# A change to a kernel

A Trainium2 kernel in raw Bass. Each change is traced through the code before it is run; then its result is given, and at the end why.

## The inputs

From the reference program:

~~~python
kernel_name = 'mk_flamingo_gated_d1_seqx_r8_94e512'
~~~

The reference program's inputs, by name, type and shape:

~~~text
x: float32 [16, 128, 128]
ctx_768: float32 [16, 120, 96]
g_xattn: float32 [1]
g_ffn: float32 [1]
L0_xattn_ln1_g: float32 [128]
L0_xattn_ln1_b: float32 [128]
L0_xattn_ln2_g: float32 [96]
L0_xattn_ln2_b: float32 [96]
L0_xattn_Wq: float32 [128, 128]
L0_xattn_bq: float32 [128]
L0_xattn_Wk: float32 [96, 128]
L0_xattn_bk: float32 [128]
L0_xattn_Wv: float32 [96, 128]
L0_xattn_bv: float32 [128]
L0_xattn_Wo: float32 [128, 128]
L0_xattn_bo: float32 [128]
L0_ffn_wqkv: float32 [2, 128, 1536]
L0_ffn_q_scale: float32 [2, 64]
L0_ffn_k_scale: float32 [2, 64]
L0_ffn_wo: float32 [2, 512, 128]
L0_ffn_ln_g: float32 [2, 128]
L0_ffn_ln_b: float32 [2, 128]
L0_ffn_w1: float32 [2, 128, 682]
L0_ffn_b1: float32 [2, 682]
L0_ffn_w2: float32 [2, 341, 128]
L0_ffn_b2: float32 [2, 128]
~~~

## The kernel

This version passes the check below. Parts that the changes do not touch are left out, as marked.

~~~python
from contextlib import ExitStack
import numpy as np
import concourse.bass as bass
from concourse import mybir
F32 = mybir.dt.float32
F32R = mybir.dt.float32r
ALU = mybir.AluOpType
ACT = mybir.ActivationFunctionType
AX = mybir.AxisListType
B, N, D = 16, 128, 128
NC, DC = 120, 96
HEADS, DH, W = 8, 64, 64
INNER = HEADS * DH
PAIRS = HEADS // 2
DEPTH = 2
HID = int(D * 4 * 2 / 3)
CH = [(0, 128), (128, 128), (256, HID - 256)]
GB = 4
NG = B // GB
EPS = 1e-5
FAR = 1e30
LN_SCALE = 2.0 ** 16
LN_BACK = 8.0 * float(np.log(2.0))
def tables():
    half = np.arange(0, DH, 2, dtype=np.float32)
    inv = (np.float32(1.0) / np.power(np.float32(10000.0), half / np.float32(DH))).astype(np.float32)
    t = np.arange(N, dtype=np.float32)
    fr = (t[:, None] * inv[None, :]).astype(np.float32)
    fr = np.concatenate([fr, fr], -1)
    base = ((half + np.float32(0.4 * DH)) / np.float32(1.4 * DH)).astype(np.float32)
    power = ((t - N // 2) / np.float32(W // 2)).astype(np.float32)
    sc = np.power(base[None, :].astype(np.float64), power[:, None])
# ... lines 33 to 42 left out
def build(nc, x, ctx_768, g_xattn, g_ffn, ln1_g, ln1_b, ln2_g, ln2_b, Wq, bq, Wk, bk, Wv, bv, Wo, bo,
          wqkv, q_scale, k_scale, wo, ln_g, ln_b, w1, b1, w2, b2, rot, mask, ident, out):
    ctx = ExitStack()
    with ctx:
        def sb(name, shape, dt=F32):
            return ctx.enter_context(nc.sbuf_tensor(name, shape, dt))
        def sem(name):
            return ctx.enter_context(nc.semaphore(name))
        def sem2(name):
            return [sem(name + "0"), sem(name + "1")]
        def sb2(name, shape, dt=F32):
            return [sb(name + "0", shape, dt), sb(name + "1", shape, dt)]
        shared = sb("shared", [128, 6 * 2 * INNER])
        class Carve:
            def __init__(self):
                self.at = 0
            def __call__(self, parts, *shape):
                size = int(np.prod(shape))
                v = shared[0:parts, self.at:self.at + size]
                self.at += size
                assert self.at <= shared.shape[1]
                return v.rearrange("p (a b) -> p a b", a=shape[0]) if len(shape) == 2 else v
        idn = sb("idn", [128, 128])
        msk = sb("msk", [128, N])
        rott = sb("rott", [128, 4, DH])
# ... lines 68 to 77 left out
        gates = sb("gates", [128, 2])
        tg = sb("tg", [128, 2])
        wqkv_raw = sb("wqkv_raw", [D, DEPTH, 3 * INNER])
        wo_raw = sb("wo_raw", [128, DEPTH, PAIRS, D])
        w1_raw = sb("w1_raw", [D, DEPTH, 2 * HID])
        w2_raw = sb("w2_raw", [128, DEPTH, 3, D])
        lgb = sb("lgb", [128, 3, DEPTH])
        b1_raw = sb("b1_raw", [128, DEPTH, 6])
        b1_all = sb("b1_all", [128, DEPTH, 6])
        qks = sb("qks", [128, DEPTH, 2, DH])
        ctab = sb("ctab", [128, DEPTH, 2, DH])
        stab = sb("stab", [128, DEPTH, 2, DH])
        w1g = sb("w1g", [D, DEPTH, 2 * HID])
        xt = sb("xt", [N, B, D])
        ct = sb("ct", [NC, B, DC])
        xs = sb("xs", [D, B, N + 1])
        hn = sb("hn", [D, B, N])
        bst = sb("bst", [128, GB, 6])
        cst = sb("cst", [128, GB, 6])
        mv, cmv = sb("mv", [128, GB, 2]), sb("cmv", [128, GB, 2])
        lnv, lnc, r1, rc = (sb(n, [128, GB]) for n in ("lnv", "lnc", "r1", "rc"))
        bst2, mv2 = sb("bst2", [128, GB, 6]), sb("mv2", [128, GB, 2])
        lnv2, r2 = sb("lnv2", [128, GB]), sb("r2", [128, GB])
        cut = Carve()
        zx, zc = cut(N, GB, D), cut(NC, GB, DC)
        x1T, c1T = cut(D, GB * N), cut(DC, GB, NC)
        xqT, xkT, xv = cut(D, GB, N), cut(D, GB, NC), cut(NC, GB, D)
        xp, xpT, xcT = cut(N, GB, NC), cut(NC, GB, N), cut(D, GB, N)
        nmx = sb("nmx", [128, GB])
        nmb = sb("nmb", [128, GB])
        xsum = sb("xsum", [128, GB])
        xri = sb("xri", [128, GB])
        xrt = sb("xrt", [128, GB])
        sqr = sb2("sqr", [N, 2 * INNER])
        ss, ssc, lns, rr = (sb2(n, [N, 2 * HEADS]) for n in ("ss", "ssc", "lns", "rr"))
        cut = Carve()
        (cs0, sn0), (cs1, sn1) = ([cut(N, 2 * INNER) for _ in range(2)] for _ in range(2))
        cs, sn = (cs0, cs1), (sn0, sn1)
        qT, kT = sb2("qT", [128, PAIRS, N]), sb2("kT", [128, PAIRS, N])
        vv = sb2("vv", [N, INNER])
        pp = [sb(f"pp{k}", [128, 2, PAIRS, 128]) for k in range(2)]
        zo = pp[1][:, 0, :, :]
        nm, psum_, pri = (sb2(n, [128, HEADS]) for n in ("nm", "psum_", "pri"))
        pT = [sb(f"pT{k}", [128, 2, PAIRS, 128]) for k in range(2)]
        oT = sb2("oT", [128, PAIRS, N])
        dsq, lnl, rstd = (sb(n, [D, N]) for n in ("dsq", "lnl", "rstd"))
        gl = sb("gl", [128, 3, 512])
        uu = [sb(f"uu{k}", [128, 3, 512]) for k in range(2)]
        cut = Carve()
        stg = [cut(D, GB, N) for _ in range(2)]
        ot = [cut(N, GB, D) for _ in range(NG)]
        ps = ctx.enter_context(nc.psum_tensor("ps", [128, 8, 512], F32))
        QB, KB, VB, TQ, TK, SA, SB, OB = range(8)
        FB = 6
        Y, DEV, VAR = slice(0, N), slice(N, 2 * N), slice(2 * N, 3 * N)
        block = ctx.enter_context(nc.Block())
        ld_x0, ld_c0, ld_x1, ld_x, ld_c, ld_w, ld_small, ld_b1, ld_st, ld_gate, ld_cols, ld_b, ld_bg, ld_wqkv = (
            sem(n) for n in ("ld_x0", "ld_c0", "ld_x1", "ld_x", "ld_c", "ld_w", "ld_small", "ld_b1", "ld_st", "ld_gate",
                             "ld_cols", "ld_b", "ld_bg", "ld_wqkv"))
        cst_v = sem("cst_v")
        cst_g = sem("cst_g")
        tanh_done = sem("tanh_done")
        tab_done = sem("tab_done")
        b1_ps, b1_done = sem("b1_ps"), sem("b1_done")
        xbias = sem("xbias")
        x_st, x_rs, x_z, x_zT, x_1T, x_c1T = (sem(n) for n in ("x_st", "x_rs", "x_z", "x_zT", "x_1T", "x_c1T"))
        x_q_ps, x_k_ps, x_v_ps, x_q, x_k, x_v = (sem(n) for n in ("x_q_ps", "x_k_ps", "x_v_ps", "x_q", "x_k", "x_v"))
        x_s, x_nm, x_p, x_ri, x_pT_ps, x_pT, x_c_ps, x_c, x_y_ps = (
            sem(n) for n in ("x_s", "x_nm", "x_p", "x_ri", "x_pT_ps", "x_pT", "x_c_ps", "x_c", "x_y_ps"))
        x_res, x_st2, x_rs2, x_z2, x_T2, x_out = (sem(n) for n in ("x_res", "x_st2", "x_rs2", "x_z2", "x_T2", "x_out"))
        layer_w1 = sem("layer_w1")
        q_ps, k_ps, v_ps = (sem(n) for n in ("q_ps", "k_ps", "v_ps"))
        sqq_done, sqk_done, sq_sum, ss_ready, ln_done, r_ready = (
            sem(n) for n in ("sqq_done", "sqk_done", "sq_sum", "ss_ready", "ln_done", "r_ready"))
        tq_done, tk_done, aq_done, ak_done, mk_done = (sem(n) for n in ("tq_done", "tk_done", "aq_done", "ak_done", "mk_done"))
        qT_ps, kT_ps, qT_ready, kT_ready, v_ready = (sem(n) for n in ("qT_ps", "kT_ps", "qT_ready", "kT_ready", "v_ready"))
        s_ps = sem("s_ps")
        nm_done, p_done, ri_ready, pn_ready, pt_ps, pt_ready = (
            sem2(n) for n in ("nm_done", "p_done", "ri_ready", "pn_ready", "pt_ps", "pt_ready"))
        o_ps, oT_ready, y_ps, x_upd = (sem(n) for n in ("o_ps", "oT_ready", "y_ps", "x_upd"))
        m_ps, d2_ready, var_ps, lnl_done, rstd_ready, hn_ready = (
            sem(n) for n in ("m_ps", "d2_ready", "var_ps", "lnl_done", "rstd_ready", "hn_ready"))
        cen_ok = sem("cen_ok")
        g_ps, gl_ready, u_ready, f_acc = (
            [sem(f"{n}{c}") for c in range(3)] for n in ("g_ps", "gl_ready", "u_ready", "f_acc"))
        f_ps, f_upd = sem("f_ps"), sem("f_upd")
        st_ready, st_T, ot_ready = (sem2(n) for n in ("st_ready", "st_T", "ot_ready"))
        stored = sem("stored")
        class Batch:
            def __init__(self, layer, n):
                self.layer = layer
                self.j = n % 2
                self.b = n
                self.i = layer * B + n
                self.end = (layer + 1) * B
        def pipeline(eng, layer, step, first=-2, before={}):
            for n in range(first, B + 2):
                before.get(n, lambda: None)()
                step(lambda d: Batch(layer, n + d), lambda d: 0 <= n + d < B)
        def groups(eng, first, both, last):
            first(0)
            for g in range(NG - 2):
                both(g, True)
            both(NG - 2, False)
            last(NG - 1)
        def apart(carrier, s, value, k):
            if carrier is nc.gpsimd:
                carrier.wait_ge(s, value)
                carrier.tensor_tensor(mark_g[:], ones[:, 0:1], ones[:, 1:2], ALU.mult)
            else:
                carrier.wait_ge(s, value)
                carrier.memset(mark_v[:, k:k + 1], 0.0)
        def h_of(b):
            return xs[:, bass.ds(b, 1), 0:N].rearrange("p o n -> p (o n)")
        def halves(t, b, nb):
            return t[0:64, bass.ds(b, nb), 0:N], t[64:128, bass.ds(b, nb), 1:N + 1]
        @block.sync
        def _(sp):
            sp.dma_start(xt[:, 0:GB, :], x[0:GB].rearrange("b n d -> n b d")).then_inc(ld_x0, 16)
            sp.dma_start(gates[:, 0:1], g_xattn.rearrange("(o d) -> o d", o=1).partition_broadcast(128)).then_inc(ld_gate, 16)
            sp.dma_start(gates[:, 1:2], g_ffn.rearrange("(o d) -> o d", o=1).partition_broadcast(128)).then_inc(ld_gate, 16)
            sp.dma_start(idn[:], ident).then_inc(ld_st, 16)
            sp.dma_start(wq_s[:], Wq).then_inc(ld_st, 16)
            sp.dma_start(wo_s[:], Wo).then_inc(ld_st, 16)
# ... lines 202 to 206 left out
            sp.dma_start(w1_raw[:], w1.rearrange("l d n -> d l n")).then_inc(ld_w, 16)
            for c, (o, m) in enumerate(CH):
                sp.dma_start(w2_raw[0:m, :, c, :], w2[:, o:o + m, :].rearrange("l p n -> p l n")).then_inc(ld_w, 16)
            for k, v in enumerate((ln_g, ln_b, b2)):
                for l in range(DEPTH):
                    sp.dma_start(lgb[:, k, l:l + 1], v[l:l + 1, :].rearrange("o p -> p o")).then_inc(ld_b, 16)
# ... lines 213 to 218 left out
        def _(pool):
# ... lines 220 to 229 left out
            T, C = nc.gpsimd.tensor_tensor, nc.gpsimd.tensor_copy
# ... lines 231 to 234 left out
            def add_bias(g):
                pool.wait_ge(x_z, 2 * GB * g + GB)
                xg = xt[:, g * GB:(g + 1) * GB, :]
                T(xg, xg, bob[:].unsqueeze(1).to_broadcast([128, GB, D]), ALU.add).then_inc(cst_g, 1)
# ... lines 239 to 246 left out
            for l in range(DEPTH):
                for s in range(2):
                    for c, (o, m) in enumerate(CH):
                        pool.dma_start(b1_raw[0:m, l, s * 3 + c:s * 3 + c + 1],
                                       b1[l:l + 1, s * HID + o:s * HID + o + m].rearrange("o p -> p o")).then_inc(ld_b1, 16)
# ... lines 252 to 254 left out
            def normalise(m, a):
                pool.wait_ge(ri_ready[a], m.i + 1)
                T(pp[m.j][:, a, :, :], pp[m.j][:, a, :, :],
                  pri[m.j][:, a * 4:a * 4 + 4].unsqueeze(2).to_broadcast([128, PAIRS, 128]), ALU.mult).then_inc(pn_ready[a], 1)
            def rotate(m, s):
                part = slice(s * INNER, (s + 1) * INNER)
                pool.wait_ge((tq_done, tk_done)[s], m.i + 1)
                T(cs[m.j][:, part], cs[m.j][:, part], sn[m.j][:, part], ALU.add).then_inc((aq_done, ak_done)[s], 1)
            def unit_k(m):
                k = cs[m.j][:, INNER:2 * INNER].rearrange("p (h d) -> p h d", d=DH)
                pool.wait_ge(ak_done, m.i + 1)
                pool.wait_ge(r_ready, m.i + 1)
                T(k, k, rr[m.j][:, HEADS:2 * HEADS].unsqueeze(2).to_broadcast([128, HEADS, DH]), ALU.mult).then_inc(mk_done, 1)
            def clamped(m):
                pool.wait_ge(sq_sum, 2 * m.i + 2)
                nc.gpsimd.tensor_scalar(ssc[m.j][:], ss[m.j][:], 1e-24, None, ALU.max).then_inc(ss_ready, 1)
            def step(at, on):
                if on(0):
                    normalise(at(0), 1)
                if on(2):
                    rotate(at(2), 0)
                    unit_k(at(2))
                if on(1):
                    normalise(at(1), 0)
                if on(3):
                    clamped(at(3))
                    rotate(at(3), 1)
# ... lines 282 to 284 left out
        def _(pe):
            mm, tr = nc.tensor.matmul, nc.tensor.transpose
            pe.wait_ge(ld_c0, 16 * 3)
            pe.wait_ge(ld_st, 16 * 3)
            def qkv(m, part):
                mm(ps[:, part, :], xs[:, m.b, 0:N], wqkv_raw[:, m.layer, part * INNER:(part + 1) * INNER],
                   start=True, stop=True).then_inc((q_ps, k_ps, v_ps)[part], 1)
            def project_q(m):
                if m.b > 0:
                    pe.wait_ge(tq_done, m.i)
                qkv(m, 0)
            def project_k(m):
                if m.b % GB == 0 and m.layer == 0:
                    pe.wait_ge(x_out, 2 * (m.b // GB) + 2)
                elif m.b % GB == 0:
                    pe.wait_ge(f_upd, 2 * ((m.layer - 1) * NG + m.b // GB) + 4)
                if m.b > 0:
                    pe.wait_ge(tk_done, m.i)
                qkv(m, 1)
            def project_v(m):
                if m.b > 0:
                    pe.wait_ge(v_ready, m.i)
                qkv(m, 2)
            def tokens_T(g):
                pe.wait_ge(x_z, 2 * GB * g + GB)
                for i in range(GB):
                    last = tr(ps[:, 0, i * 128:i * 128 + 128], zx[:, i, :], idn[:])
                last.then_inc(x_zT, 1)
            def context_T(g):
                pe.wait_ge(x_z, 2 * GB * g + 2 * GB)
                for i in range(GB):
                    last = tr(ps[0:DC, 1, i * NC:(i + 1) * NC], zc[:, i, :], idn[0:NC, 0:NC])
                last.then_inc(x_zT, 1)
            def q_in(g):
                pe.wait_ge(x_1T, g + 1)
                mm(ps[:, 2, :], wq_s[:], x1T[:], start=True, stop=True).then_inc(x_q_ps, 1)
            def k_in(g):
                pe.wait_ge(x_c1T, g + 1)
                mm(ps[:, 3, 0:GB * NC], wk_s[:], c1T[:].rearrange("p b n -> p (b n)"), start=True, stop=True).then_inc(x_k_ps, 1)
            def v_in(g):
                for i in range(GB):
                    last = mm(ps[0:NC, 4, i * D:(i + 1) * D], c1T[:, i, :], wv_s[:], start=True, stop=True)
                last.then_inc(x_v_ps, 1)
            def scores(g):
                pe.wait_ge(x_q, g + 1)
                pe.wait_ge(x_k, g + 1)
                for i in range(GB):
                    last = mm(ps[:, 5, i * NC:(i + 1) * NC], xqT[:, i, :], xkT[:, i, :], start=True, stop=True)
                last.then_inc(x_s, 1)
            def probs_T(g):
                pe.wait_ge(x_p, GB * g + GB)
                for i in range(GB):
                    last = tr(ps[0:NC, 6, i * N:(i + 1) * N], xp[:, i, :], idn[:])
                last.then_inc(x_pT_ps, 1)
            def mix(g):
                pe.wait_ge(x_pT, g + 1)
                pe.wait_ge(x_v, g + 1)
                for i in range(GB):
                    last = mm(ps[:, 7, i * N:(i + 1) * N], xv[:, i, :], xpT[:, i, :], start=True, stop=True)
                last.then_inc(x_c_ps, 1)
            def project(g):
                pe.wait_ge(x_c, g + 1)
                for i in range(GB):
                    last = mm(ps[:, 7, i * D:(i + 1) * D], xcT[:, i, :], wo_s[:], start=True, stop=True)
                last.then_inc(x_y_ps, 1)
            def out_T(g):
                pe.wait_ge(x_z2, GB * g + GB)
                for i in range(GB):
                    last = tr(ps[:, 7, i * N:(i + 1) * N], zo[:, i, :], idn[:])
                last.then_inc(x_T2, 1)
            def first(g):
                tokens_T(g)
                context_T(g)
                q_in(g)
                k_in(g)
                v_in(g)
                scores(g)
            def both(g, _):
                tokens_T(g + 1)
                probs_T(g)
                context_T(g + 1)
                mix(g)
                q_in(g + 1)
                project(g)
                k_in(g + 1)
                v_in(g + 1)
                scores(g + 1)
                out_T(g)
            def last_group(g):
                probs_T(g)
                pe.wait_ge(ld_wqkv, 16)
                project_k(Batch(0, 0))
                mix(g)
                project(g)
                pe.wait_ge(ld_w, 16 * 5)
                pe.wait_ge(ld_b, 16 * 6)
                pe.wait_ge(cen_ok, 1)
                for l in range(DEPTH):
                    for s in range(2):
                        for c, (o, m) in enumerate(CH):
                            k = l * 6 + s * 3 + c
                            last = mm(ps[0:m, 3, k:k + 1], w1_raw[:, l, s * HID + o:s * HID + o + m], lgb[:, 1, l:l + 1],
                                      start=True, stop=True)
                last.then_inc(b1_ps, 1)
            groups(pe, first, both, last_group)
            def hidden(layer, g, c, halves_=(0, 1)):
                o, m = CH[c]
                hg = hn[:, g * GB:(g + 1) * GB, :].rearrange("p b n -> p (b n)")
                for s in halves_:
                    o2 = s * HID + o
                    last = mm(ps[0:m, 2 * c + s, :], w1g[:, layer, o2:o2 + m], hg, start=True, stop=True)
                if 1 in halves_:
                    last.then_inc(g_ps[c], 1)
            def rows_T(m, s):
                if m.b >= 2:
                    pe.wait_ge(pt_ready[s], m.i - 1)
                pe.wait_ge((aq_done, mk_done)[s], m.i + 1)
                for c in range(PAIRS):
                    last = tr(ps[:, TQ + s, c * 128:(c + 1) * 128],
                              cs[m.j][:, s * INNER + c * 128:s * INNER + (c + 1) * 128], idn[:])
                last.then_inc((qT_ps, kT_ps)[s], 1)
            def scores_(m):
                pe.wait_ge(qT_ready, m.i + 1)
                pe.wait_ge(kT_ready, m.i + 1)
                if m.b > 0:
                    pe.wait_ge(nm_done[0], m.i)
                    pe.wait_ge(nm_done[1], m.i)
                for c in range(PAIRS):
                    for a in range(2):
                        r = slice(a * 64, a * 64 + 64)
                        last = mm(ps[:, SA + a, c * 128:(c + 1) * 128], qT[m.j][r, c, :], kT[m.j][r, c, :], start=True, stop=True)
                last.then_inc(s_ps, 1)
            def weights_T(m, a):
                if m.b + 1 < B:
                    pe.wait_ge((qT_ready, kT_ready)[a], m.i + 2)
                else:
                    pe.wait_ge(pt_ready[a], m.i)
                pe.wait_ge(pn_ready[a], m.i + 1)
                for c in range(PAIRS):
                    last = tr(ps[:, TQ + a, c * 128:(c + 1) * 128], pp[m.j][:, a, c, :], idn[:])
                last.then_inc(pt_ps[a], 1)
            def attend(m):
                if m.b > 0:
                    pe.wait_ge(hn_ready, m.i)
                pe.wait_ge(v_ready, m.i + 1)
                pe.wait_ge(pt_ready[0], m.i + 1)
                pe.wait_ge(pt_ready[1], m.i + 1)
                for c in range(PAIRS):
                    for a in range(2):
                        h = 2 * c + a
                        last = mm(ps[a * 64:a * 64 + 64, OB, c * 128:(c + 1) * 128], vv[m.j][:, h * DH:(h + 1) * DH],
                                  pT[m.j][:, a, c, :], start=True, stop=True)
                last.then_inc(o_ps, 1)
            def out_proj(m):
                pe.wait_ge(oT_ready, m.i + 1)
                for c in range(PAIRS):
                    last = mm(ps[:, OB, Y], wo_raw[:, m.layer, c, :], oT[m.j][:, c, :], start=(c == 0), stop=(c == PAIRS - 1))
                last.then_inc(y_ps, 1)
            def deviation(m):
                pe.wait_ge(x_upd, 2 * m.i + 2)
                mm(ps[:, OB, DEV], cen[:], h_of(m.b), start=True, stop=True).then_inc(m_ps, 1)
            def variance(m):
                pe.wait_ge(d2_ready, m.i + 1)
                mm(ps[:, OB, VAR], ones[:], dsq[:], start=True, stop=True).then_inc(var_ps, 1)
            def step(at, on):
                if on(2):
                    project_v(at(2))
                    rows_T(at(2), 0)
                if on(0):
                    out_proj(at(0))
                if on(2):
                    rows_T(at(2), 1)
                if on(4):
                    project_q(at(4))
                if on(0) and at(0).b == B - 3:
                    m = at(0)
                    pe.wait_ge(layer_w1, m.layer + 1)
                    pe.wait_ge(tk_done, m.end)
                    pe.wait_ge(tq_done, m.end)
                    hidden(m.layer, 0, 0)
                if on(0) and not on(1):
                    hidden(at(0).layer, 0, 1)
                if on(0):
                    deviation(at(0))
                if on(1):
                    weights_T(at(1), 0)
                if on(0) and not on(1):
                    hidden(at(0).layer, 0, 2, [0])
                if on(0):
                    variance(at(0))
                if on(2):
                    scores_(at(2))
                if on(1):
                    weights_T(at(1), 1)
                if on(5):
                    project_k(at(5))
                if on(1):
                    attend(at(1))
            def back(gl_, c):
                o, m = CH[c]
                layer, bank = gl_ // NG, FB + gl_ % 2
                pe.wait_ge(u_ready[c], gl_ + 1)
                if c == 0 and gl_ % NG >= 2:
                    pe.wait_ge(f_upd, 2 * (gl_ - 2) + 4)
                mm(ps[:, bank, :], w2_raw[0:m, layer, c, :], uu[gl_ % 2][0:m, c, :],
                   start=(c == 0), stop=(c == 2)).then_inc(f_acc[c], 1)
            def final_T(g):
                j = g % 2
                pe.wait_ge(st_ready[j], 2 * (g // 2) + 2)
                if g >= 2:
                    pe.wait_ge(ot_ready[j], g // 2)
                for i in range(GB):
                    last = tr(ps[:, j, i * 128:(i + 1) * 128], stg[j][:, i, :], idn[:])
                last.then_inc(st_T[j], 1)
            for layer in range(DEPTH):
                pipeline(pe, layer, step, -4, before={-3: lambda: out_T(NG - 1)} if layer == 0 else {})
                hidden(layer, 0, 2, [1])
                pe.wait_ge(hn_ready, B * (layer + 1))
                for g in range(NG - 1):
                    gl_ = layer * NG + g
                    for c in range(3):
                        pe.wait_ge(u_ready[c], gl_ + 1)
                        hidden(layer, g + 1, c)
                        back(gl_, c)
                gl_ = layer * NG + NG - 1
                back(gl_, 0)
                back(gl_, 1)
                if layer + 1 < DEPTH:
                    project_k(Batch(layer + 1, 0))
                else:
                    final_T(0)
                back(gl_, 2)
# ... lines 517 to 519 left out
        def _(act):
            A = nc.scalar.activation
            for k, (v, n) in enumerate(((ln1_g, D), (ln1_b, D), (ln2_g, DC), (ln2_b, DC), (bq, D), (bk, D))):
                act.dma_start(cols[0:n, k:k + 1], v.rearrange("(p o) -> p o", o=1)).then_inc(ld_cols, 16)
            act.wait_ge(ld_gate, 16 * 2)
# ... lines 525 to 527 left out
            def squares(m, s):
                act.wait_ge((q_ps, k_ps)[s], m.i + 1)
                A(sqr[m.j][:, s * INNER:(s + 1) * INNER], ps[:, s, :], ACT.Square).then_inc((sqq_done, sqk_done)[s], 1)
            def lengths(m):
                act.wait_ge(ss_ready, m.i + 1)
                A(lns[m.j][:], ssc[m.j][:], ACT.Ln, scale=LN_SCALE).then_inc(ln_done, 1)
                act.wait_ge(ln_done, m.i + 1)
                A(rr[m.j][:], lns[m.j][:], ACT.Exp, scale=-0.5, bias=backt[:]).then_inc(r_ready, 1)
            def norms(g):
                act.wait_ge(x_st, 16 * g + 16)
                A(lnv[:], mv[:, :, 1], ACT.Ln, bias=eps2t[:], scale=1.0 + EPS).then_inc(x_rs, 1)
                A(lnc[0:NC, :], cmv[0:NC, :, 1], ACT.Ln, bias=epst[0:NC, :]).then_inc(x_rs, 1)
                act.wait_ge(x_rs, 4 * g + 2)
                A(r1[:], lnv[:], ACT.Exp, scale=-0.5).then_inc(x_rs, 1)
                A(rc[0:NC, :], lnc[0:NC, :], ACT.Exp, scale=-0.5).then_inc(x_rs, 1)
            def q_out(g):
                act.wait_ge(x_q_ps, g + 1)
                A(xqT[:].rearrange("p b n -> p (b n)"), ps[:, 2, :], ACT.Identity, bias=cols[:, 4:5]).then_inc(x_q, 1)
            def exps(g):
                act.wait_ge(x_nm, 2 * g + 2)
                for i in range(GB):
                    A(xp[:, i, :], ps[:, 5, i * NC:(i + 1) * NC], ACT.Exp, bias=nmb[:, i:i + 1], scale=float(D) ** -0.5,
                      accum_out=xsum[:, i:i + 1]).then_inc(x_p, 1)
            def mixed(g):
                act.wait_ge(x_c_ps, g + 1)
                A(xcT[:].rearrange("p b n -> p (b n)"), ps[:, 7, :], ACT.Copy).then_inc(x_c, 1)
            def norm_out(g):
                act.wait_ge(x_st2, 2 * GB * g + 2 * GB)
                A(lnv2[:], mv2[:, :, 1], ACT.Ln, bias=epst[:]).then_inc(x_rs2, 1)
                act.wait_ge(x_rs2, 2 * g + 1)
                A(r2[:], lnv2[:], ACT.Exp, scale=-0.5).then_inc(x_rs2, 1)
            def results(g):
                act.wait_ge(x_T2, g + 1)
                lo, hi = halves(xs, g * GB, GB)
                A(lo, ps[0:64, 7, :].rearrange("p (b n) -> p b n", b=GB), ACT.Copy).then_inc(x_out, 1)
                A(hi, ps[64:128, 7, :].rearrange("p (b n) -> p b n", b=GB), ACT.Copy).then_inc(x_out, 1)
            def probs_T(g):
                act.wait_ge(x_pT_ps, g + 1)
                A(xpT[:].rearrange("p b n -> p (b n)"), ps[0:NC, 6, :], ACT.Copy).then_inc(x_pT, 1)
            def context_affine(g):
                act.wait_ge(x_zT, 2 * g + 2)
                A(c1T[:].rearrange("p b n -> p (b n)"), ps[0:DC, 1, 0:GB * NC], ACT.Identity, scale=cols[0:DC, 2:3],
                  bias=cols[0:DC, 3:4]).then_inc(x_c1T, 1)
            def k_out(g):
                act.wait_ge(x_k_ps, g + 1)
                A(xkT[:].rearrange("p b n -> p (b n)"), ps[:, 3, 0:GB * NC], ACT.Identity, bias=cols[:, 5:6]).then_inc(x_k, 1)
            def first(g):
                norms(g)
                act.wait_ge(ld_cols, 16 * 6)
                context_affine(g)
                q_out(g)
                norms(g + 1)
                k_out(g)
                exps(g)
            def both(g, more):
                probs_T(g)
                context_affine(g + 1)
                mixed(g)
                q_out(g + 1)
                k_out(g + 1)
                if more:
                    norms(g + 2)
                norm_out(g)
                exps(g + 1)
                results(g)
            def last_group(g):
                probs_T(g)
                mixed(g)
                norm_out(g)
            groups(act, first, both, last_group)
            def weights(m, a):
                act.wait_ge(nm_done[a], m.i + 1)
                for c in range(PAIRS):
                    A(pp[m.j][:, a, c, :], pp[m.j][:, a, c, :], ACT.Exp, bias=nm[m.j][:, a * 4 + c:a * 4 + c + 1],
                      scale=-1.0, accum_out=psum_[m.j][:, a * 4 + c:a * 4 + c + 1]).then_inc(p_done[a], 1)
            def weights_out(m, a):
                act.wait_ge(pt_ps[a], m.i + 1)
                A(pT[m.j][:, a, :, :].rearrange("p c n -> p (c n)"), ps[:, TQ + a, :], ACT.Copy).then_inc(pt_ready[a], 1)
            def heads_out(m):
                act.wait_ge(o_ps, m.i + 1)
                A(oT[m.j][:].rearrange("p c n -> p (c n)"), ps[:, OB, :], ACT.Copy).then_inc(oT_ready, 1)
            def q_rows(m):
                act.wait_ge(qT_ps, m.i + 1)
                A(qT[m.j][:].rearrange("p c n -> p (c n)"), ps[:, TQ, :], ACT.Copy).then_inc(qT_ready, 1)
            def dev_square(m):
                act.wait_ge(m_ps, m.i + 1)
                A(dsq[:], ps[:, OB, DEV], ACT.Square).then_inc(d2_ready, 1)
            def dev_rstd(m):
                act.wait_ge(var_ps, m.i + 1)
                A(lnl[:], ps[:, OB, VAR], ACT.Ln, bias=epst[:]).then_inc(lnl_done, 1)
                act.wait_ge(lnl_done, m.i + 1)
                A(rstd[:], lnl[:], ACT.Exp, scale=-0.5).then_inc(rstd_ready, 1)
            def step(at, on):
                if on(1):
                    weights(at(1), 0)
                if on(0):
                    heads_out(at(0))
                if on(1):
                    weights(at(1), 1)
                if on(2):
                    q_rows(at(2))
                if on(4):
                    squares(at(4), 1)
                if on(0):
                    dev_square(at(0))
                if on(3):
                    lengths(at(3))
                if on(0):
                    dev_rstd(at(0))
                if on(1):
                    weights_out(at(1), 0)
                if on(4):
                    squares(at(4), 0)
                if on(1):
                    weights_out(at(1), 1)
            def unshifted(g):
                j = g % 2
                lo, hi = halves(xs, g * GB, GB)
                if g >= 2:
                    act.wait_ge(st_T[j], g // 2)
                act.wait_ge(f_upd, 2 * NG * (DEPTH - 1) + 2 * g + 3)
                A(stg[j][0:64, :, :], lo, ACT.Copy).then_inc(st_ready[j], 1)
                act.wait_ge(f_upd, 2 * NG * (DEPTH - 1) + 2 * g + 4)
                A(stg[j][64:128, :, :], hi, ACT.Copy).then_inc(st_ready[j], 1)
            for layer in range(DEPTH):
                pipeline(act, layer, step, -4, before={-3: lambda: results(NG - 1)} if layer == 0 else {})
                nc.scalar.preload_act_table_set("gelu_and_others")
                def chunk(gl_, c):
                    o, m = CH[c]
                    act.wait_ge(g_ps[c], gl_ + 1)
                    A(gl[0:m, c, :], ps[0:m, 2 * c + 1, :], ACT.Gelu, bias=b1_all[0:m, gl_ // NG, 3 + c:4 + c]).then_inc(gl_ready[c], 1)
# ... lines 659 to 662 left out
                if layer + 1 == DEPTH:
                    unshifted(0)
                else:
                    nc.scalar.preload_act_table_set("natural_log_exp_and_others")
            for g in range(1, NG):
                unshifted(g)
        @block.vector
        def _(dve):
            V = nc.vector
# ... lines 672 to 678 left out
            dve.wait_ge(cst_v, 5)
            V.tensor_tensor(cen[:], idn[:], ones[:], ALU.subtract).then_inc(cen_ok, 1)
            def row(t, b):
                return t[:, bass.ds(b, 1), :].rearrange("p o d -> p (o d)")
            def stats(g):
                for i in range(GB):
                    V.bn_stats(bst[:, i, :], row(xt, g * GB + i)).then_inc(x_st, 1)
                    V.bn_stats(cst[0:NC, i, :], row(ct, g * GB + i)).then_inc(x_st, 1)
                apart(V, x_st, 16 * g + 8, 2)
                for i in range(GB):
                    V.bn_aggr(mv[:, i, :], bst[:, i, :]).then_inc(x_st, 1)
                    V.bn_aggr(cmv[0:NC, i, :], cst[0:NC, i, :]).then_inc(x_st, 1)
            def normed(g):
                dve.wait_ge(x_st, 16 * g + 16)
                dve.wait_ge(x_rs, 4 * g + 4)
                for i in range(GB):
                    V.tensor_scalar(zx[:, i, :], row(xt, g * GB + i), mv[:, i, 0:1], r1[:, i:i + 1],
                                    ALU.subtract, ALU.mult).then_inc(x_z, 1)
                for i in range(GB):
                    V.tensor_scalar(zc[:, i, :], row(ct, g * GB + i), cmv[0:NC, i, 0:1], rc[0:NC, i:i + 1],
                                    ALU.subtract, ALU.mult).then_inc(x_z, 1)
            def affine(g):
                dve.wait_ge(x_zT, 2 * g + 1)
                V.tensor_scalar(x1T[:], ps[:, 0, :], cols[:, 0:1], cols[:, 1:2], ALU.mult, ALU.add).then_inc(x_1T, 1)
            def v_out(g):
                dve.wait_ge(x_v_ps, g + 1)
                V.tensor_tensor(xv[:], ps[0:NC, 4, :].rearrange("p (b d) -> p b d", b=GB),
                                bvb[0:NC, :].unsqueeze(1).to_broadcast([NC, GB, D]), ALU.add).then_inc(x_v, 1)
            def maxima(g):
                dve.wait_ge(x_s, g + 1)
                V.tensor_reduce(nmx[:], ps[:, 5, 0:GB * NC].rearrange("p (b n) -> p b n", b=GB), AX.X, ALU.max).then_inc(x_nm, 1)
                dve.wait_ge(x_nm, 2 * g + 1)
                V.tensor_scalar(nmb[:], nmx[:], -float(D) ** -0.5, None, ALU.mult).then_inc(x_nm, 1)
            def sums(g):
                dve.wait_ge(x_p, GB * g + GB)
                V.reciprocal(xri[:], xsum[:]).then_inc(x_ri, 1)
                dve.wait_ge(x_ri, 2 * g + 1)
                V.tensor_scalar(xrt[:], xri[:], tg[:, 0:1], None, ALU.mult).then_inc(x_ri, 1)
# ... lines 717 to 729 left out
            def stack_in(g):
                dve.wait_ge(x_st2, 2 * GB * g + 2 * GB)
                dve.wait_ge(x_rs2, 2 * g + 2)
                for i in range(GB):
                    V.tensor_scalar(zo[:, i, :], row(xt, g * GB + i), mv2[:, i, 0:1], r2[:, i:i + 1],
                                    ALU.subtract, ALU.mult).then_inc(x_z2, 1)
            def first(g):
                dve.wait_ge(ld_x0, 16)
                dve.wait_ge(ld_c0, 16 * 3)
                stats(g)
                normed(g)
                dve.wait_ge(ld_cols, 16 * 6)
                affine(g)
                dve.wait_ge(ld_x1, 16 * 2)
                stats(g + 1)
                dve.wait_ge(ld_bg, 16 * 2)
                v_out(g)
                maxima(g)
                dve.wait_ge(ld_x, 16)
                dve.wait_ge(ld_c, 16)
            def both(g, more):
                normed(g + 1)
                affine(g + 1)
                sums(g)
                if more:
                    stats(g + 2)
                residual(g)
                v_out(g + 1)
                maxima(g + 1)
                stack_in(g)
            def last_group(g):
                sums(g)
                residual(g)
                stack_in(g)
            groups(dve, first, both, last_group)
            dve.wait_ge(ld_b1, 16 * 12)
            dve.wait_ge(b1_ps, 1)
            for c, (o, m) in enumerate(CH):
                V.tensor_tensor(b1_all[0:m, :, c::3], ps[0:m, 3, 0:12].rearrange("p (l s c) -> p l s c", l=2, s=2)[:, :, :, c],
                                b1_raw[0:m, :, c::3], ALU.add).then_inc(b1_done, 1)
            def heads(t, s):
                return t[:, s * INNER:(s + 1) * INNER].rearrange("p (h d) -> p h d", d=DH)
            def turns(m, s):
                dve.wait_ge((sqq_done, sqk_done)[s], m.i + 1)
                if s == 1 and m.i >= 2:
                    dve.wait_ge(kT_ps, m.i - 1)
                x_, done = ps[:, QB + s, :].rearrange("p (h d) -> p h d", d=DH), (tq_done, tk_done)[s]
                V.tensor_tensor(heads(cs[m.j], s), x_, ctab[:, m.layer, s, :].unsqueeze(1).to_broadcast([128, HEADS, DH]), ALU.mult)
                for u in range(2):
                    o_, i_ = slice(u * 32, u * 32 + 32), slice(32 - u * 32, 64 - u * 32)
                    last = V.tensor_tensor(heads(sn[m.j], s)[:, :, o_], x_[:, :, i_],
                                           stab[:, m.layer, s, o_].unsqueeze(1).to_broadcast([128, HEADS, 32]), ALU.mult)
                last.then_inc(done, 1)
            def squared(m, s):
                dve.wait_ge((sqq_done, sqk_done)[s], m.i + 1)
                V.tensor_reduce(ss[m.j][:, s * HEADS:(s + 1) * HEADS], heads(sqr[m.j], s), AX.X, ALU.add).then_inc(sq_sum, 1)
            def maxima_(m, a):
                dve.wait_ge(r_ready, m.i + 1)
                apart(V, s_ps, m.i + 1, a)
                for c in range(PAIRS):
                    h = 2 * c + a
                    last = V.tensor_tensor_reduce(out=pp[m.j][:, a, c, :], in0=ps[:, SA + a, c * 128:(c + 1) * 128], in1=msk[:],
                                                  scale=rr[m.j][:, h:h + 1], scalar=3e38, op0=ALU.add, op1=ALU.min,
                                                  accum_out=nm[m.j][:, a * 4 + c:a * 4 + c + 1])
                last.then_inc(nm_done[a], 1)
            def inverse(m, a):
                dve.wait_ge(p_done[a], PAIRS * m.i + PAIRS)
                V.reciprocal(pri[m.j][:, a * 4:a * 4 + 4], psum_[m.j][:, a * 4:a * 4 + 4]).then_inc(ri_ready[a], 1)
            def k_rows(m):
                dve.wait_ge(kT_ps, m.i + 1)
                V.tensor_copy(kT[m.j][:].rearrange("p c n -> p (c n)"), ps[:, TK, :]).then_inc(kT_ready, 1)
            def v_rows(m):
                dve.wait_ge(v_ps, m.i + 1)
                V.tensor_copy(vv[m.j][:], ps[:, VB, :]).then_inc(v_ready, 1)
            def attn_residual(m):
                dve.wait_ge(y_ps, m.i + 1)
                for t, q in zip(halves(xs, m.b, 1), (0, 64)):
                    t = t.rearrange("p o n -> p (o n)")
                    V.tensor_tensor(t, ps[q:q + 64, OB, Y], t, ALU.add).then_inc(x_upd, 1)
            def normed_h(m):
                dve.wait_ge(rstd_ready, m.i + 1)
                V.tensor_tensor(hn[:, m.b, :], ps[:, OB, DEV], rstd[:], ALU.mult).then_inc(hn_ready, 1)
            def w1_in(layer):
                V.tensor_scalar(w1g[:, layer, :], w1_raw[:, layer, :], lgb[:, 0, layer:layer + 1], None, ALU.mult).then_inc(layer_w1, 1)
            def step(at, on):
                if on(1):
                    maxima_(at(1), 0)
                    maxima_(at(1), 1)
                if on(3):
                    squared(at(3), 0)
                    squared(at(3), 1)
                elif on(2):
                    w1_in(at(2).layer)
                if on(1):
                    inverse(at(1), 0)
                if on(3):
                    turns(at(3), 0)
                if on(0):
                    attn_residual(at(0))
                if on(2):
                    k_rows(at(2))
                if on(1):
                    inverse(at(1), 1)
                if on(2):
                    v_rows(at(2))
                if on(4):
                    turns(at(4), 1)
                if on(0):
                    normed_h(at(0))
            dve.wait_ge(ld_small, 16 * 4)
            dve.wait_ge(tab_done, 6)
            def result(g):
                j = g % 2
                dve.wait_ge(st_T[j], g // 2 + 1)
                V.scalar_tensor_tensor(out=ot[g][:].rearrange("p b n -> p (b n)"), in0=ps[:, j, :], scalar=tg[:, 1:2],
                                       in1=xt[:, g * GB:(g + 1) * GB, :].rearrange("p b n -> p (b n)"),
                                       op0=ALU.mult, op1=ALU.add).then_inc(ot_ready[j], 1)
            for layer in range(DEPTH):
                pipeline(dve, layer, step, -4)
                def gate(gl_, c):
                    o, m = CH[c]
                    dve.wait_ge(gl_ready[c], gl_ + 1)
                    if gl_ >= 2:
                        dve.wait_ge(f_acc[c], gl_ - 1)
                    V.scalar_tensor_tensor(out=uu[gl_ % 2][0:m, c, :], in0=ps[0:m, 2 * c, :], scalar=b1_all[0:m, gl_ // NG, c:c + 1],
                                           in1=gl[0:m, c, :], op0=ALU.add, op1=ALU.mult).then_inc(u_ready[c], 1)
                def update(g, gl_):
                    dve.wait_ge(f_acc[2], gl_ + 1)
                    for t, q in zip(halves(xs, g * GB, GB), (0, 64)):
                        V.scalar_tensor_tensor(out=t, in0=ps[q:q + 64, FB + gl_ % 2, :].rearrange("p (b n) -> p b n", b=GB),
                                               scalar=lgb[q:q + 64, 2, gl_ // NG:gl_ // NG + 1], in1=t, op0=ALU.add, op1=ALU.add).then_inc(f_upd, 1)
# ... lines 861 to 871 left out
_INS = ["x", "ctx_768", "g_xattn", "g_ffn"] + ["L0_xattn_" + n for n in (
    "ln1_g", "ln1_b", "ln2_g", "ln2_b", "Wq", "bq", "Wk", "bk", "Wv", "bv", "Wo", "bo")] + ["L0_ffn_" + n for n in (
    "wqkv", "q_scale", "k_scale", "wo", "ln_g", "ln_b", "w1", "b1", "w2", "b2")]
def kernel(**inputs):
# ... lines 876 to 881 left out
    for name, a in given.items():
        arrays[f"in_{name}_dram"] = a
        args.append(nc.dram_tensor(f"in_{name}_dram", a.shape, mybir.dt.from_np(a.dtype), kind="ExternalInput").ap())
    args.append(nc.dram_tensor("out_0_dram", (B, N, D), F32, kind="ExternalOutput").ap())
# ... lines 886 to 889 left out
~~~

## The check

Each version is built for the chip and then run in the instruction-level simulator with its race detector on. The run must end, and the outputs must be finite and agree with the reference within bounds. A version can fail by a data race, a semaphore race, a deadlock, NaN or inf, wrong values, a read of memory that it has not written, or a refusal by the build. The simulator fills memory that was never written with NaN and refuses most reads of bytes that still belong to an earlier tile. The race detector takes semaphore waits and drains, with what follows from them, as order. Queue order serves between TensorE's matmuls and transposes, except in the row-tile case below; on another engine it does not order a compute instruction's write after an earlier compute instruction's read, whatever the distance. It also counts as data races, when nothing orders them, two engines on one PSUM bank and 32-partition quadrant, reads included; two matmuls from different row tiles of one tiling mode into one bank and quadrant; and two Pool instructions in which different Q7 cores both read or both write the same 16 partitions, the cores being counted from each operand's start partition. A wait on an engine's compute instruction covers its earlier compute instructions. Most reads of SBUF or PSUM bytes last written under another tensor's name are refused, padding included.

## Change 1, to the kernel above

~~~diff
--- before.py
+++ after.py
@@ -150,10 +150,11 @@
         sqq_done, sqk_done, sq_sum, ss_ready, ln_done, r_ready = (
             sem(n) for n in ("sqq_done", "sqk_done", "sq_sum", "ss_ready", "ln_done", "r_ready"))
         tq_done, tk_done, aq_done, ak_done, mk_done = (sem(n) for n in ("tq_done", "tk_done", "aq_done", "ak_done", "mk_done"))
-        qT_ps, kT_ps, qT_ready, kT_ready, v_ready = (sem(n) for n in ("qT_ps", "kT_ps", "qT_ready", "kT_ready", "v_ready"))
+        rT_ps, qT_ready, kT_ready, v_ready = (sem(n) for n in ("rT_ps", "qT_ready", "kT_ready", "v_ready"))
         s_ps = sem("s_ps")
-        nm_done, p_done, ri_ready, pn_ready, pt_ps, pt_ready = (
-            sem2(n) for n in ("nm_done", "p_done", "ri_ready", "pn_ready", "pt_ps", "pt_ready"))
+        pt_ps = sem("pt_ps")
+        nm_done, p_done, ri_ready, pn_ready, pt_ready = (
+            sem2(n) for n in ("nm_done", "p_done", "ri_ready", "pn_ready", "pt_ready"))
         o_ps, oT_ready, y_ps, x_upd = (sem(n) for n in ("o_ps", "oT_ready", "y_ps", "x_upd"))
         m_ps, d2_ready, var_ps, lnl_done, rstd_ready, hn_ready = (
             sem(n) for n in ("m_ps", "d2_ready", "var_ps", "lnl_done", "rstd_ready", "hn_ready"))
@@ -395,14 +396,21 @@
                     last = mm(ps[0:m, 2 * c + s, :], w1g[:, layer, o2:o2 + m], hg, start=True, stop=True)
                 if 1 in halves_:
                     last.then_inc(g_ps[c], 1)
-            def rows_T(m, s):
+            def row_tiles(first, second, to_first, to_second, done):
+                for part in range(2):
+                    for c in range(PAIRS):
+                        for t, bank, half in ((first, to_first, part), (second, to_second, 1 - part)):
+                            r = slice(half * 64, half * 64 + 64)
+                            last = tr(ps[:, bank, c * 128 + half * 64:c * 128 + half * 64 + 64], t(c)[r, :], idn[r, r])
+                last.then_inc(done, 1)
+            def rows_T(m):
                 if m.b >= 2:
-                    pe.wait_ge(pt_ready[s], m.i - 1)
-                pe.wait_ge((aq_done, mk_done)[s], m.i + 1)
-                for c in range(PAIRS):
-                    last = tr(ps[:, TQ + s, c * 128:(c + 1) * 128],
-                              cs[m.j][:, s * INNER + c * 128:s * INNER + (c + 1) * 128], idn[:])
-                last.then_inc((qT_ps, kT_ps)[s], 1)
+                    pe.wait_ge(pt_ready[0], m.i - 1)
+                    pe.wait_ge(pt_ready[1], m.i - 1)
+                pe.wait_ge(aq_done, m.i + 1)
+                pe.wait_ge(mk_done, m.i + 1)
+                row_tiles(lambda c: cs[m.j][:, c * 128:(c + 1) * 128],
+                          lambda c: cs[m.j][:, INNER + c * 128:INNER + (c + 1) * 128], TQ, TK, rT_ps)
             def scores_(m):
                 pe.wait_ge(qT_ready, m.i + 1)
                 pe.wait_ge(kT_ready, m.i + 1)
@@ -414,15 +422,16 @@
                         r = slice(a * 64, a * 64 + 64)
                         last = mm(ps[:, SA + a, c * 128:(c + 1) * 128], qT[m.j][r, c, :], kT[m.j][r, c, :], start=True, stop=True)
                 last.then_inc(s_ps, 1)
-            def weights_T(m, a):
+            def weights_T(m):
                 if m.b + 1 < B:
-                    pe.wait_ge((qT_ready, kT_ready)[a], m.i + 2)
-                else:
-                    pe.wait_ge(pt_ready[a], m.i)
-                pe.wait_ge(pn_ready[a], m.i + 1)
-                for c in range(PAIRS):
-                    last = tr(ps[:, TQ + a, c * 128:(c + 1) * 128], pp[m.j][:, a, c, :], idn[:])
-                last.then_inc(pt_ps[a], 1)
+                    pe.wait_ge(qT_ready, m.i + 2)
+                    pe.wait_ge(kT_ready, m.i + 2)
+                elif m.i > 0:
+                    pe.wait_ge(pt_ready[0], m.i)
+                    pe.wait_ge(pt_ready[1], m.i)
+                pe.wait_ge(pn_ready[0], m.i + 1)
+                pe.wait_ge(pn_ready[1], m.i + 1)
+                row_tiles(lambda c: pp[m.j][:, 0, c, :], lambda c: pp[m.j][:, 1, c, :], TQ, TK, pt_ps)
             def attend(m):
                 if m.b > 0:
                     pe.wait_ge(hn_ready, m.i)
@@ -449,11 +458,10 @@
             def step(at, on):
                 if on(2):
                     project_v(at(2))
-                    rows_T(at(2), 0)
                 if on(0):
                     out_proj(at(0))
                 if on(2):
-                    rows_T(at(2), 1)
+                    rows_T(at(2))
                 if on(4):
                     project_q(at(4))
                 if on(0) and at(0).b == B - 3:
@@ -466,8 +474,6 @@
                     hidden(at(0).layer, 0, 1)
                 if on(0):
                     deviation(at(0))
-                if on(1):
-                    weights_T(at(1), 0)
                 if on(0) and not on(1):
                     hidden(at(0).layer, 0, 2, [0])
                 if on(0):
@@ -475,7 +481,7 @@
                 if on(2):
                     scores_(at(2))
                 if on(1):
-                    weights_T(at(1), 1)
+                    weights_T(at(1))
                 if on(5):
                     project_k(at(5))
                 if on(1):
@@ -601,13 +607,13 @@
                     A(pp[m.j][:, a, c, :], pp[m.j][:, a, c, :], ACT.Exp, bias=nm[m.j][:, a * 4 + c:a * 4 + c + 1],
                       scale=-1.0, accum_out=psum_[m.j][:, a * 4 + c:a * 4 + c + 1]).then_inc(p_done[a], 1)
             def weights_out(m, a):
-                act.wait_ge(pt_ps[a], m.i + 1)
+                act.wait_ge(pt_ps, m.i + 1)
                 A(pT[m.j][:, a, :, :].rearrange("p c n -> p (c n)"), ps[:, TQ + a, :], ACT.Copy).then_inc(pt_ready[a], 1)
             def heads_out(m):
                 act.wait_ge(o_ps, m.i + 1)
                 A(oT[m.j][:].rearrange("p c n -> p (c n)"), ps[:, OB, :], ACT.Copy).then_inc(oT_ready, 1)
             def q_rows(m):
-                act.wait_ge(qT_ps, m.i + 1)
+                act.wait_ge(rT_ps, m.i + 1)
                 A(qT[m.j][:].rearrange("p c n -> p (c n)"), ps[:, TQ, :], ACT.Copy).then_inc(qT_ready, 1)
             def dev_square(m):
                 act.wait_ge(m_ps, m.i + 1)
@@ -772,7 +778,7 @@
             def turns(m, s):
                 dve.wait_ge((sqq_done, sqk_done)[s], m.i + 1)
                 if s == 1 and m.i >= 2:
-                    dve.wait_ge(kT_ps, m.i - 1)
+                    dve.wait_ge(rT_ps, m.i - 1)
                 x_, done = ps[:, QB + s, :].rearrange("p (h d) -> p h d", d=DH), (tq_done, tk_done)[s]
                 V.tensor_tensor(heads(cs[m.j], s), x_, ctab[:, m.layer, s, :].unsqueeze(1).to_broadcast([128, HEADS, DH]), ALU.mult)
                 for u in range(2):
@@ -796,7 +802,7 @@
                 dve.wait_ge(p_done[a], PAIRS * m.i + PAIRS)
                 V.reciprocal(pri[m.j][:, a * 4:a * 4 + 4], psum_[m.j][:, a * 4:a * 4 + 4]).then_inc(ri_ready[a], 1)
             def k_rows(m):
-                dve.wait_ge(kT_ps, m.i + 1)
+                dve.wait_ge(rT_ps, m.i + 1)
                 V.tensor_copy(kT[m.j][:].rearrange("p c n -> p (c n)"), ps[:, TK, :]).then_inc(kT_ready, 1)
             def v_rows(m):
                 dve.wait_ge(v_ps, m.i + 1)
~~~

### Trace

1. The diff, hunk by hunk.
- Semaphores: `qT_ps`, `kT_ps` merge into `rT_ps`; the pair `pt_ps[0..1]` becomes one `pt_ps`.
- New `row_tiles` and merged `rows_T(m)`: 16 transposes of [64, 128] slices of `cs[m.j]` with `idn[r, r]` into banks TQ = 3 and TK = 4; waits `pt_ready[0..1]`, `aq_done`, `mk_done`.
- Merged `weights_T(m)`: the same helper on `pp[m.j]`, banks 3 and 4; waits `qT_ready`, `kT_ready`, `pt_ready`, `pn_ready`.
- PE `step`: one `rows_T` after `out_proj`; one `weights_T` after `scores_`.
- ACT `weights_out` waits `pt_ps`; `q_rows` waits `rT_ps`.
- DVE `turns` and `k_rows` wait `rT_ps`.

2. Shapes and values of `row_tiles`. Input `t(c)[r, :]` is 64 partitions by 128 columns, starting at partition 0 or 64. `idn[r, r]` is the 64×64 diagonal block at the same partitions, itself an identity. The output `ps[:, bank, c*128 + half*64 : +64]` is 128 partitions by 64 fp32 columns, so token rows of half h land in columns h*64 onward of block c. Over part 0 and 1 each bank receives both halves of all four blocks: columns 0 to 511, each once. The result equals the old full transpose. Both operands start at the same partition and the output is fp32 in PSUM from partition 0. The Trainium skill (TensorE: Matmul & The Clock Gate) takes the row tile from the operands' start partition, so half 0 is row tile 0 and half 1 is row tile 64. `scores_` uses the same 64-row tiling with matmuls; whether the builder accepts it for `tr` is not visible in the printed lines.

3. Which row tile writes which bank, run by hand.
- part 0, c = 0..3: bank 3 with half 0 (rows 0-63, columns 0-63, 128-191, 256-319, 384-447); bank 4 with half 1 (rows 64-127, columns 64-127, ...).
- part 1, c = 0..3: bank 3 with half 1; bank 4 with half 0.
The eighth instruction writes bank 4 from row tile 64, the seventh writes bank 3 from row tile 0. The ninth writes bank 3, columns 64-127, from row tile 64; the tenth writes bank 4 from row tile 0. All outputs span partitions 0-127, all four quadrants.

4. Is there order between part 0 and part 1? The loop body holds only `tr`; the single `last.then_inc(done, 1)` is after both parts, and no `wait_ge` or drain stands between them. Queue order does not count between two row tiles of one tiling mode that write one bank and quadrant. The Trainium skill (PSUM — Partial Sum Buffer) states that different row tiles may not access one bank at the same time, that software must synchronise them, and that the chip raises a collision error or gives wrong sums. Disjoint columns do not help, since the unit is bank and quadrant. Compare `scores_`: there `SA + a` is fixed to row tile `a`, so a bank never changes tile. Here bank 3 takes row tile 0 and then row tile 64 of the same 64-row mode, unordered; bank 4 likewise. This is a bank conflict on every call of `row_tiles`.

5. Is the first call reached? PE pipeline layer 0 starts at n = -4; `rows_T(at(2))` for batch 0 runs at n = -2. It waits `aq_done >= 1` and `mk_done >= 1`. Pool `rotate(0, 0)` waits `tq_done >= 1`, from DVE `turns(0, 0)` at n = -3, which waits `sqq_done`, from ACT `squares(0, 0)`, which waits `q_ps` from `project_q(0)` at PE n = -4. `unit_k(0)` waits `ak_done` and `r_ready`, from `rotate(0, 1)` and `lengths(0)`; these hang on `project_k(Batch(0, 0))` in `last_group`. The old `rows_T(0, 1)` stood at this place with `mk_done`, and `aq_done` was awaited earlier in the same step. None of these producers waits on `rT_ps` for batch 0: the wait in `turns` applies only for `m.i >= 2`. The Pool lines 282 to 284 that start its pipeline are left out. On the printed lines the call is reached, in step n = -2.

6. Is there a cycle from moving `weights_T(·, 0)` later? PE step n now runs: `project_v(n+2)`, `out_proj(n)`, `rows_T(n+2)`, `project_q(n+4)`, `deviation(n)`, `variance(n)`, `scores_(n+2)`, `weights_T(n+1)`, `project_k(n+5)`, `attend(n+1)`. ACT step n runs `weights(n+1, 0)`, `heads_out(n)`, `weights(n+1, 1)`, `q_rows(n+2)`, `squares(n+4, 1)`, `dev_square(n)`, `lengths(n+3)`, `dev_rstd(n)`, `weights_out(n+1, 0)`, `squares(n+4, 0)`, `weights_out(n+1, 1)`.
- `weights_out(n+1, 0)` needs `weights_T(n+1)`. Before it PE needs `d2_ready` and `qT_ready`, both from ACT lines ahead of `weights_out`.
- `scores_(n+2)` needs `kT_ready` from DVE `k_rows(n+2)`. DVE step n first runs `squared(n+3, 0)` and `turns(n+3, 0)`, needing `squares(n+3, 0)` of ACT step n-1, and `attn_residual(n)`, needing `out_proj(n)`. All precede.
- `weights_T(n+1)` needs `pn_ready[1] >= i+1`: Pool `normalise(n+1, 1)`, after DVE `inverse(n+1, 1)`, which follows `k_rows(n+2)`. The old second call had this same wait at this same place.
- `rows_T(n+2)` needs `aq_done` from `rotate(n+2, 0)` after DVE step n-1, and `pt_ready >= i-1` from ACT step n-1.
- `q_rows(n+2)` now waits for the merged `rows_T`, which follows `out_proj(n)`, needing `heads_out(n)`; that is ahead of `q_rows` on ACT.
No cycle appears.

7. Semaphore counts. `rT_ps` and `pt_ps` each rise once per batch from TensorE alone, so batch i gives i+1: 1 for batch 0, 9 for batch 8, 16 at the end of layer 0, 32 at the end. Readers wait `m.i + 1`. `turns(m, 1)` waits `rT_ps >= m.i - 1`, batch i-2, the last TensorE reader of that `cs[m.j]` slot. The `elif m.i > 0` branch is entered only at b = 15, i = 15 or 31, always true. One incrementing engine per semaphore, so every threshold has one meaning.

8. Readers of banks 3 and 4. ACT `q_rows` reads bank 3 and DVE `k_rows` bank 4 after all 16 transposes: different banks. `weights_T` waits both readies at i+2 before overwriting. At b = 15 it waits `pt_ready >= i`; `scores_(15)` earlier waited both readies of batch 15. `hidden(layer, 0, 1)` writes banks 2 and 3 at n = 15, after `attend(15)` waited both `pt_ready` at i+1. These accesses stay ordered.

9. Weighing. Values, counts and cross-engine order hold, and no deadlock shows. The fault of step 4 is certain on every schedule: the ninth transpose of `rows_T` for batch 0 writes bank 3 from row tile 64 with nothing ordering it against the row tile 0 writes. A build refusal of the 64-row transpose would come earlier, but no printed line supports it. The forecast is a data race, a PSUM bank conflict between row tiles.

Verdict before the run: it fails with a data race (chance of passing: 7 in 100).

### Result

The version failed with a data race.

~~~text
PsumBankConflict: PSUM bank conflict (core 0): PE WRITE(ps) and the earlier PE WRITE(ps) both use PSUM bank 3, partitions 0-31, and nothing orders them: the earlier instruction is PE instruction #161 and engine PE is only synchronized with PE instructions through #151. PSUM collision: two Tensor Engine matmuls from different row tiles (stationary operands at SBUF partitions 0 and 64, tiling mode 64x128) write the same PSUM bank quadrant (partitions 0-127 and 0-127) without ordering. The PE array runs different row tiles of one tiling mode concurrently; on trn2 this is NRT error 1004 (PSUM_COLLISION) at 4 or more fp32 columns per matmul and silently wrong sums at 1-2 columns.
Prior Instruction I-760 :  PE Matmult out=[dt.float32@ps_set+1920:[[4096, 128], [1, 64]]] in=[dt.float32@idn_set:[[128, 64], [1, 64]], dt.float32@shared_set+384:[[6144, 64], [1, 128]]] start_tensor_calc=True stop_tensor_calc=True is_transpose=True tile_size=(64, 128) tile_position=(0, 0) 
Current Instruction I-762 :  PE Matmult out=[dt.float32@ps_set+1600:[[4096, 128], [1, 64]]] in=[dt.float32@idn_set+8256:[[128, 64], [1, 64]], dt.float32@shared_set+393216:[[6144, 64], [1, 128]]] start_tensor_calc=True stop_tensor_calc=True is_transpose=True tile_size=(64, 128) tile_position=(64, 0) 
~~~

## Trying a fix

Step 4 found this fault. In bank 3, I-760 at ps_set+1920 is part 0, `c` = 3, tile_position (0, 0). I-762 at ps_set+1600 is part 1, `c` = 0, tile_position (64, 0). A completion wait between the parts keeps the paired row tiles.

~~~diff
--- before.py
+++ after.py
@@ -154,4 +154,5 @@
         s_ps = sem("s_ps")
         pt_ps = sem("pt_ps")
+        rT_half, pt_half = sem("rT_half"), sem("pt_half")
         nm_done, p_done, ri_ready, pn_ready, pt_ready = (
             sem2(n) for n in ("nm_done", "p_done", "ri_ready", "pn_ready", "pt_ready"))
@@ -397,5 +398,5 @@
                 if 1 in halves_:
                     last.then_inc(g_ps[c], 1)
-            def row_tiles(first, second, to_first, to_second, done):
+            def row_tiles(first, second, to_first, to_second, done, halfway, value):
                 for part in range(2):
                     for c in range(PAIRS):
@@ -403,4 +404,7 @@
                             r = slice(half * 64, half * 64 + 64)
                             last = tr(ps[:, bank, c * 128 + half * 64:c * 128 + half * 64 + 64], t(c)[r, :], idn[r, r])
+                    if part == 0:
+                        last.then_inc(halfway, 1)
+                        pe.wait_ge(halfway, value)
                 last.then_inc(done, 1)
             def rows_T(m):
@@ -411,5 +415,5 @@
                 pe.wait_ge(mk_done, m.i + 1)
                 row_tiles(lambda c: cs[m.j][:, c * 128:(c + 1) * 128],
-                          lambda c: cs[m.j][:, INNER + c * 128:INNER + (c + 1) * 128], TQ, TK, rT_ps)
+                          lambda c: cs[m.j][:, INNER + c * 128:INNER + (c + 1) * 128], TQ, TK, rT_ps, rT_half, m.i + 1)
             def scores_(m):
                 pe.wait_ge(qT_ready, m.i + 1)
@@ -432,5 +436,5 @@
                 pe.wait_ge(pn_ready[0], m.i + 1)
                 pe.wait_ge(pn_ready[1], m.i + 1)
-                row_tiles(lambda c: pp[m.j][:, 0, c, :], lambda c: pp[m.j][:, 1, c, :], TQ, TK, pt_ps)
+                row_tiles(lambda c: pp[m.j][:, 0, c, :], lambda c: pp[m.j][:, 1, c, :], TQ, TK, pt_ps, pt_half, m.i + 1)
             def attend(m):
                 if m.b > 0:
~~~

The eighth transpose signals and its completion covers all of part 0, so both banks may change row tile. Each new semaphore rises once per batch, matching `m.i + 1`, and its producer precedes the wait. Between calls, the ready waits order the banks already. The change removed two semaphores, so adding two restores the count. The remaining risk is a second fault in the merged order that this conflict hid; none shows in the printed lines. Chance of passing: 88 in 100.

The patched version passed the check.

The patched version passed, so the wait after the eighth transpose orders the row-tile change in both `rows_T` and `weights_T`, and no second fault showed; it was not run on a chip. The patch cures the fault and keeps the paired row tiles and merged calls. It gives up the overlap between part 0 and part 1. Tying each bank to one row tile inside `row_tiles` would also do, but the copies out of the banks must then rejoin the halves. No run tested either call's wait alone.

## Why change 1 failed

The rule comes from the message and from the Trainium skill (PSUM — Partial Sum Buffer), which agree: two row tiles of one tiling mode may not write one bank and quadrant without order, even at disjoint columns. A chip would be harmed: 64 fp32 columns give error 1004 (not run on a chip). The original wrote these banks with full `idn[:]` transposes, a single tile, so queue order served.

The trace in hindsight. The forecast was right, by the real cause; steps 3 and 4 decided it. The result settles the doubt of steps 2 and 9: the builder accepts the 64-row transpose, `tile_size=(64, 128)`. Step 5 rested on the left-out Pool lines that start its pipeline, so which batch made the reported call is likely batch 0, not shown. The first run stopped at the conflict, so steps 6 to 8 were not run to the end in it; the patched version keeps the waits they name, adds one between the parts, and passed. The trace named no second fault.

To carry over. When a change splits TensorE matmuls or transposes into row tiles, list for each PSUM bank the start partitions of the operands that write it; a bank and quadrant written from two row tiles of one tiling mode needs a completion wait or a drain between them, or the row tiles must write different banks or quadrants.
